# A change to a kernel

A Trainium2 kernel in raw Bass for eight cores. Each change is traced through the code before it is run; then its result is given, and at the end why.

## The inputs

From the reference program:

~~~python
kernel_name = 'mk_conv_seq_d2_conv_nchw192_9d1003'
~~~

The reference program's inputs, by name, type and shape, before any split over the cores:

~~~text
x: float32 [4, 192, 128, 128]
L0_conv_g1: float32 [192]
L0_conv_b1: float32 [192]
L0_conv_w_qkv: float32 [576, 192, 1, 1]
L0_conv_w_dw: float32 [576, 1, 3, 3]
L0_conv_temp: float32 [6, 1, 1]
L0_conv_w_head: float32 [6, 6, 3, 3]
L0_conv_w_proj: float32 [192, 192, 1, 1]
L0_conv_g2: float32 [192]
L0_conv_b2: float32 [192]
L0_conv_w_fc1: float32 [384, 192]
L0_conv_b_fc1: float32 [384]
L0_conv_w_fc2: float32 [192, 384]
L0_conv_b_fc2: float32 [192]
L0_conv_w_sa: float32 [1, 192, 3, 3]
L0_conv_b_sa: float32 [1]
L1_conv_ln_w: float32 [192]
L1_conv_ln_b: float32 [192]
L1_conv_in_proj_w: float32 [384, 192]
L1_conv_conv_w: float32 [192, 1, 3, 3]
L1_conv_conv_b: float32 [192]
L1_conv_x_proj_w: float32 [4, 20, 192]
L1_conv_dt_proj_w: float32 [4, 192, 12]
L1_conv_dt_proj_b: float32 [4, 192]
L1_conv_A_log: float32 [4, 192, 4]
L1_conv_Ds: float32 [4, 192]
L1_conv_out_norm_w: float32 [192]
L1_conv_out_norm_b: float32 [192]
L1_conv_out_proj_w: float32 [192, 192]
~~~

## The kernel

This version passes the check below. Parts that the changes do not touch are left out, as marked.

~~~python
import concourse.bass as bass
from concourse import mybir
from contextlib import ExitStack
import numpy as np
FP32 = mybir.dt.float32
BF16 = mybir.dt.bfloat16
FP32R = mybir.dt.float32r
ALU = mybir.AluOpType
ACT = mybir.ActivationFunctionType
AXX = mybir.AxisListType.X
B, C, HH, WW = 1, 192, 128, 128
CORES, IMAGES = 8, 4
L = HH * WW
P = 96
ROWS = 4
NPX = ROWS * WW
CHUNKS = HH // ROWS
HEADS, HD = 6, 32
HID = 384
TAPS = [(dy, dx) for dy in range(3) for dx in range(3)]
PLANE = (HH + 2) * (WW + 2)
LN_EPS = 1e-5
DMA = 16
# ... lines 24 to 29 left out
        self.pairs = b * (CHUNKS // 2) + self.half
# ... lines 31 to 33 left out
        self.is_first = known and self.s == 0
        self.is_real = not known or 0 <= self.s < CHUNKS
        self.is_last = known and self.s == CHUNKS
        self.is_convolved = self.is_real or self.is_last
    def back(self, k):
        return Chunk(self.b, self.j, self.i - k)
# ... lines 40 to 52 left out
def attention_statistics(nc, d):
    with ExitStack() as ctx:
        def sb(name, shape, dt=FP32):
            return ctx.enter_context(nc.sbuf_tensor("a_" + name, shape, dt))
        def ps(name, shape):
            return ctx.enter_context(nc.psum_tensor("a_" + name, shape, FP32))
# ... lines 59 to 61 left out
        def sem(name):
            sems.append(nc.alloc_semaphore("a_" + name))
            return sems[-1]
        PRODS = 6
# ... lines 66 to 68 left out
        ln_gb = sb("ln_gb", [P, 2, 2])
        wqkv = sb("wqkv", [P, 2, 3 * C])
        wdw = sb("wdw", [P, 6, 9])
# ... lines 72 to 77 left out
        consts = sb("consts", [P, 2])
# ... lines 79 to 83 left out
        rstd = sb("rstd", [P, 2, NPX])
        x1 = [sb(f"x1{p}", [P, 2, NPX]) for p in range(2)]
        raw = [sb(f"raw{p}", [P, 4, ROWS + 2, WW + 2]) for p in range(2)]
        v_raw = [sb(f"v_raw{p}", [P, 2, NPX]) for p in range(2)]
        zeros = sb("zeros", [P, WW])
        prod = [sb(f"prod{i}", [P, ROWS + 2, WW]) for i in range(PRODS)]
# ... lines 90 to 109 left out
        stat_ps = ps("stat_ps", [P, NPX])
# ... lines 111 to 136 left out
        ln_done = sem("ln_done")
        r_ready = sem("r_ready")
        xr_done = sem("xr_done")
# ... lines 140 to 146 left out
        conv_seq = sem("conv_seq")
        prod_ready = sem("prod_ready")
        add_seq = sem("add_seq")
# ... lines 150 to 159 left out
        VTAPS, PTAPS, PSUMS = 27, 9, 8
# ... lines 161 to 165 left out
        LATE = 5
# ... lines 167 to 247 left out
            def add(k, t):
                pool.wait_ge(prod_ready, k.c * PTAPS + t + 1)
                if t == 1:
                    if k.c >= 2:
                        pool.wait_ge(qt_ready, k.c * 2 - 2)
                    first = prod[(k.c * PTAPS) % PRODS][:]
                else:
                    pool.wait_ge(add_seq, k.c * PSUMS + t - 1)
                    first = qc[k.p][:]
                nc.gpsimd.tensor_tensor(qc[k.p][:], first, prod[(k.c * PTAPS + t) % PRODS][:], ALU.add).then_inc(add_seq, 1)
# ... lines 258 to 272 left out
        def _(dve):
# ... lines 274 to 278 left out
            def conv(k, tiles, op0, row=0):
                done = k.c * VTAPS + op0
                for t, (dy, dx) in enumerate(TAPS):
                    for h, (src, out) in enumerate(tiles):
                        window = raw[k.p][:, src, dy + row:dy + ROWS, dx:dx + WW]
                        w = wdw[:, src, t:t + 1]
                        if t == 0:
                            ins = nc.vector.tensor_scalar(out, window, w, None, ALU.mult)
                        else:
                            dve.wait_ge(conv_seq, done + len(tiles) * (t - 1) + h + 1)
                            ins = nc.vector.scalar_tensor_tensor(out, window, w, out, ALU.mult, ALU.add)
                        ins.then_inc(conv_seq, 1)
# ... lines 291 to 327 left out
            def step(k):
                now, older = k.back(1), k.back(3)
# ... lines 330 to 411 left out
        def _(act):
            act.wait_ge(w_ready, 2)
            def square(k):
                act.wait_ge(xc_ready, k.q + 1)
                act.wait_ge(sq_summed, k.q)
                nc.scalar.activation(sq[:], xc[k.p][:], ACT.Square).then_inc(sq_ready, 1)
            def deviation(k):
                act.wait_ge(var_ready, k.q + 1)
                act.wait_ge(xr_done, k.q)
                nc.scalar.activation(rstd[:, 0], stat_ps[:], ACT.Ln, bias=consts[:, 0:1]).then_inc(ln_done, 1)
                act.wait_ge(ln_done, k.q + 1)
                nc.scalar.activation(rstd[:, 1], rstd[:, 0], ACT.Exp, scale=-0.5, bias=consts[:, 1:2]).then_inc(r_ready, 1)
# ... lines 424 to 430 left out
            def take_qkv(k, tiles):
# ... lines 432 to 436 left out
                for t in tiles:
# ... lines 438 to 441 left out
                    else:
                        act.wait_ge(v_stored[k.p], k.pairs * DMA)
                        nc.scalar.copy(v_raw[k.p][:, t - 4], qkv_ps[t % 2][:]).then_inc(qkv_evac, 1)
# ... lines 445 to 448 left out
            def take_q(k, i):
                act.wait_ge(gram_done, k.c)
                act.wait_ge(qt_ready, k.c * 2 + i + 1)
                nc.scalar.copy(qkt[:, 2 * i:2 * i + 2, :, 0, :], qt_ps[i][:]).then_inc(qt_evac, 1)
            def take_k(k, i):
                act.wait_ge(kt_ready, k.c * 2 + i + 1)
                nc.scalar.copy(qkt[:, 2 * i:2 * i + 2, :, 1, :], kt_ps[:]).then_inc(kt_evac, 1)
            def product(k, t):
                if t == 0:
                    act.wait_ge(raw_ready, k.c + 1)
                chunk, tap = divmod(k.c * PTAPS + t - PRODS, PTAPS)
                if chunk >= 0:
                    act.wait_ge(add_seq, chunk * PSUMS + max(tap, 1))
                dy, dx = TAPS[t]
                out = prod[(k.c * PTAPS + t) % PRODS]
                nc.scalar.activation(out[:, 0:ROWS], raw[k.p][:, 1, dy:dy + ROWS, dx:dx + WW], ACT.Identity,
                                     scale=wdw[:, 1, t:t + 1], bias=consts[:, 1:2])
                nc.scalar.activation(out[:, ROWS:ROWS + 2], raw[k.p][:, 0, dy + 1:dy + 3, dx:dx + WW], ACT.Identity,
                                     scale=wdw[:, 0, t:t + 1], bias=consts[:, 1:2]).then_inc(prod_ready, 1)
            def square_k(k):
                act.wait_ge(conv_seq, k.c * VTAPS + 18)
                rows = slice(1 if k.is_first else 0, 1 if k.is_last else ROWS)
                for h in range(2):
                    if k.c or h:
                        act.wait_ge(square_seq, k.c * 2 + h)
                    ins = nc.scalar.activation(k_squares[:, rows], kc[k.p][:, h, rows], ACT.Square,
                                               accum_out=k_sums[:, h, k.c:k.c + 1])
                    ins.then_inc(square_seq, 1)
                act.wait_ge(square_seq, k.c * 2 + 2)
                act.sem_inc(k_squared, 1)
            def step(k):
                older = k.back(3)
                def products(lo, hi):
                    for n in range(lo, hi):
                        if older.is_convolved:
                            product(older, n)
# ... lines 485 to 515 left out
            def end(b):
# ... lines 517 to 519 left out
                nc.scalar.activation(nks[:], nk[:], ACT.Sqrt, bias=consts[:, 1:2]).then_inc(fin_s, 1)
# ... lines 521 to 529 left out
        def _(pe):
# ... lines 531 to 540 left out
            def q_transpose(k, i):
                pe.wait_ge(qt_evac, k.c * 2)
                pe.wait_ge(add_seq, (k.c + 1) * PSUMS)
# ... lines 544 to 546 left out
                if i == 1:
                    pe.wait_ge(conv_seq, (k.c + 1) * VTAPS)
                    last = nc.tensor.transpose(qt_ps[i][:, 1, 0], q_low[k.p][:, 0], ident[:])
                last.then_inc(qt_ready, 1)
            def k_transpose(k, i):
                pe.wait_ge(conv_seq, k.c * VTAPS + 18)
# ... lines 553 to 557 left out
            def gram(k):
# ... lines 559 to 561 left out
                for n, r in enumerate(rows):
                    for h in range(2):
                        last = nc.tensor.matmul(gram_ps[:, h, 0:2 * P], qkt[:, r, h, 0], qkt[:, r, h],
                                                start=k.is_first and n == 0, stop=True, skip_group_check=True)
                last.then_inc(gram_done, 1)
            def qkv(k, tiles):
                pe.wait_ge(x1_ready, k.q + 1)
                for t in tiles:
# ... lines 570 to 574 left out
            def mean(k):
                pe.wait_ge(x_summed, k.q + 1)
                pe.wait_ge(r_ready, k.q)
                nc.tensor.matmul(stat_ps[:], mean_w[:], x_sum[:], start=True, stop=True).then_inc(mu_ready, 1)
            def variance(k):
                pe.wait_ge(sq_summed, k.q + 1)
                nc.tensor.matmul(stat_ps[:], mean_w[:], sq_sum[:], start=True, stop=True).then_inc(var_ready, 1)
            def start(b):
                pe.wait_ge(img_done, b)
            def step(k):
# ... lines 585 to 590 left out
                if k.is_real:
                    mean(k)
# ... lines 593 to 600 left out
            def end(b):
# ... lines 602 to 608 left out
                for o in range(2):
                    for n, (h, dx) in enumerate((h, dx) for h in range(2) for dx in range(3)):
                        last = nc.tensor.matmul(conv_ps[:, o], head_conv[:, h, dx, o * P:(o + 1) * P],
                                                s_pad[:, h, dx:dx + HD], start=(n == 0), stop=(n == 5))
# ... lines 613 to 617 left out
            image_loop(pe, step, LATE, start, end)
def attention_and_mlp(nc, d):
    with ExitStack() as ctx:
        def sb(name, shape, dt=FP32):
            return ctx.enter_context(nc.sbuf_tensor("b_" + name, shape, dt))
        def ps(name, shape):
            return ctx.enter_context(nc.psum_tensor("b_" + name, shape, FP32))
        sems = []
        ctx.callback(nc.all_engine_barrier)
        ctx.callback(nc.clear_and_free_semaphores, sems)
# ... lines 628 to 634 stand in the diff
        b1 = sb("b1", [128, 3])
        w1_high, w1_low = sb("w1_high", [P, 2, HID], FP32R), sb("w1_low", [P, 2, HID], FP32R)
        w2_high, w2_low = sb("w2_high", [128, 3, C], FP32R), sb("w2_low", [128, 3, C], FP32R)
        w2 = sb("w2", [128, 3, C])
        b2 = sb("b2", [P, 2])
        wsa = sb("wsa", [P, 2, 9])
        consts = sb("consts", [P, 2])
        zeros = sb("zeros", [9 * PLANE // 1300, 1300])
        mt = sb("mt", [P, 2, C])
# ... lines 644 to 650 stand in the diff
        xg = [sb(f"xg{p}", [P, 2, NPX]) for p in range(2)]
# ... lines 652 to 669 stand in the diff
        mt_loaded = sem("mt_loaded")
        xv_loaded = [sem(f"xv_loaded{p}") for p in range(2)]
        x2_stored = [sem(f"x2_stored{p}") for p in range(2)]
# ... lines 673 to 680 stand in the diff
        x2_ready = sem("x2_ready")
        mu_ready = sem("mu_ready")
        xc_ready = sem("xc_ready")
        sq_ready = sem("sq_ready")
# ... lines 685 to 697 stand in the diff
        y_ready = sem("y_ready")
        y_gelu = sem("y_gelu")
        taps_ready = sem("taps_ready")
        taps_copied = sem("taps_copied")
        loads = [(ln_gb, d["ln2_gb"]), (w1, d["w1"]), (b1, d["b1"]), (w2, d["w2"]), (b2, d["b2"]), (wsa, d["wsa"]), (wdw, d["wdw"])]
        x1v, vv, x2v, yv = (d[k].rearrange("b (h p) n -> b p h n", h=2) for k in ("x1", "v", "x2", "y"))
        planes = d["planes"][:, 0:9 * PLANE].rearrange("b (t r c) -> b t r c", t=9, c=WW + 2)
        TOTAL = B * CHUNKS
        class Turn:
            def __init__(self, j, i, b=0):
                self.j, self.i, self.p, self.b = j, i, i % 2, b
                self.q = 2 * j + i
                self.pairs = j + i // 2
                known = isinstance(j, int)
                self.is_first = known and self.q == 0
# ... lines 713 to 719 stand in the diff
            for j in range(2, CHUNKS // 2):
                step(Turn(j, 0))
                step(Turn(j, 1))
            for b in range(1, B):
# ... lines 724 to 726 left out
            for i in range(LATE):
                step(Turn(0, TOTAL + i))
        block = ctx.enter_context(nc.Block())
        @block.sync
        def _(sp):
            def load(b, s, p, waits=True):
# ... lines 733 to 735 left out
                sp.dma_start(x1[p][:], x1v[b, :, :, px]).then_inc(xv_loaded[p], DMA)
                rows = bass.ds(s * NPX, (ROWS + 2) * WW)
                for h in range(2):
                    sp.dma_start(raw[p][:, h, :, 1:WW + 1],
                                 vv[b, :, h, rows].rearrange("p (r w) -> p r w", w=WW)).then_inc(xv_loaded[p], DMA)
# ... lines 741 to 743 left out
            def store_y(b, s, p):
                sp.wait_ge(y_gelu, (b * CHUNKS + s + 1) * 2)
                sp.dma_start(yv[b, :, :, bass.ds(s * NPX, NPX)], y[p][:]).then_inc(y_stored[p], DMA)
            def store_taps(b, s, p):
                sp.wait_ge(taps_copied, b * CHUNKS + s + 1)
                sp.dma_start(planes[b, :, bass.ds(s * ROWS + 1, ROWS), 1:WW + 1],
                             taps[p][:].rearrange("t (r w) -> t r w", w=WW)).then_inc(taps_stored[p], DMA)
            def place(b, s, first):
                if isinstance(s, int) and s < 0:
                    return None if first else (b - 1, s + CHUNKS)
                if isinstance(s, int) and s >= CHUNKS:
                    return b + 1, s - CHUNKS
                return b, s
            def step(b, s, p, first, last):
# ... lines 758 to 769 stand in the diff
                for s in range(4):
                    step(b, s, s % 2, first, last)
                for j in range(2, CHUNKS // 2 - 1):
                    for p in range(2):
                        step(b, j * 2 + p, p, first, last)
                for s in (CHUNKS - 2, CHUNKS - 1):
                    step(b, s, s % 2, first, last)
# ... lines 777 to 779 left out
                sp.dma_start(dst[:], src).then_inc(w_loaded, DMA)
            load(0, 1, 1, waits=False)
            for b in range(B):
# ... lines 783 to 793 stand in the diff
                sp.wait_ge(taps_stored[p], DMA * B * CHUNKS // 2)
        @block.gpsimd
        def _(pool):
            nc.gpsimd.memset(zeros[:], 0.0)
            nc.gpsimd.memset(mean_w[:], 1.0 / C)
            nc.gpsimd.memset(consts[:, 0:1], LN_EPS)
            for p in range(2):
                nc.gpsimd.memset(raw[p][:, :, :, 0:1], 0.0)
                nc.gpsimd.memset(raw[p][:, :, :, WW + 1:WW + 2], 0.0)
            nc.gpsimd.memset(consts[:, 1:2], 0.0).then_inc(w_ready, 1)
            def sum_squares(k):
                pool.wait_ge(sq_ready, k.q + 1)
                pool.wait_ge(var_ready, k.q)
                nc.gpsimd.tensor_tensor(sq_sum[:], sq[:, 0], sq[:, 1], ALU.add).then_inc(sq_summed, 1)
            def sum_x2(k):
# ... lines 809 to 842 stand in the diff
            nc.vector.tensor_tensor(w1_low[:], w1[:], w1_high[:].bitcast(FP32), ALU.subtract)
            nc.vector.tensor_tensor(w2_low[:], w2[:], w2_high[:].bitcast(FP32), ALU.subtract).then_inc(w_split, 1)
# ... lines 845 to 851 stand in the diff
                dve.wait_ge(xv_loaded[k.p], (k.pairs + 1) * IN_DMAS * DMA)
                dve.wait_ge(o_ready, k.q + 1)
                dve.wait_ge(x2_stored[k.p], k.pairs * DMA)
                if not k.is_first:
                    dve.wait_ge(x2_summed, k.q - 1)
                nc.vector.tensor_tensor(x2[k.p][:], x1[k.p][:], o_ps[:], ALU.add).then_inc(x2_ready, 1)
# ... lines 858 to 939 stand in the diff
                nc.scalar.activation(sq[:], xn[k.p][:], ACT.Square).then_inc(sq_ready, 1)
# ... lines 941 to 1009 stand in the diff
                nc.tensor.matmul(stat_ps[:], mean_w[:], sq_sum[:], start=True, stop=True).then_inc(var_ready, 1)
# ... lines 1011 to 1017 stand in the diff
                        last = nc.tensor.matmul(o_ps[:, o], mt[:, h, P * o:P * o + P], v[k.p][:, h].rearrange("p r w -> p (r w)"),
                                                start=(h == 0), stop=(h == 1))
# ... lines 1020 to 1054 stand in the diff
def gate_and_scan_inputs(nc, d):
    with ExitStack() as ctx:
        def sb(name, shape, dt=FP32):
            return ctx.enter_context(nc.sbuf_tensor("c_" + name, shape, dt))
        def ps(name, shape):
            return ctx.enter_context(nc.psum_tensor("c_" + name, shape, FP32))
# ... lines 1061 to 1063 left out
        def sem(name):
            sems.append(nc.alloc_semaphore("c_" + name))
            return sems[-1]
        mean_w = sb("mean_w", [P, P])
        ones = sb("ones", [P, P])
        ln_gb = sb("ln_gb", [P, 2, 2])
# ... lines 1070 to 1074 left out
        consts = sb("consts", [P, 2])
# ... lines 1076 to 1079 left out
        taps = [sb(f"taps{p}", [P, NPX]) for p in range(2)]
        gate = sb("gate", [P, NPX])
        x4 = [sb(f"x4{p}", [P, 2, NPX]) for p in range(2)]
        xn = [sb(f"xn{p}", [P, 2, NPX]) for p in range(2)]
        xg = [sb(f"xg{p}", [P, 2, NPX]) for p in range(2)]
# ... lines 1085 to 1087 left out
        prod = [sb(f"prod{p}", [P, 2, ROWS, WW]) for p in range(2)]
        rstd = sb("rstd", [P, 2, NPX])
        raw = [sb(f"raw{p}", [P, 2, ROWS + 2, WW + 2]) for p in range(2)]
        zeros = sb("zeros", [P, WW])
        acc = [sb(f"acc{p}", [P, 2, ROWS, WW]) for p in range(2)]
        sz = [sb(f"sz{p}", [P, 2, NPX]) for p in range(2)]
        u = [sb(f"u{p}", [P, 2, ROWS, WW]) for p in range(2)]
        xd = [sb(f"xd{p}", [NDT + NBC, NPX]) for p in range(2)]
        u_back = [sb(f"u_back{p}", [P, ROWS, WW]) for p in range(2)]
        gate_ps = ps("gate_ps", [P, NPX])
        mean_ps = ps("mean_ps", [P, NPX])
        var_ps = ps("var_ps", [P, NPX])
        xz_ps = [ps(f"xz_ps{t}", [P, NPX]) for t in range(4)]
        xd_ps = ps("xd_ps", [P, NPX])
# ... lines 1102 to 1107 left out
        bias_ready = sem("bias_ready")
# ... lines 1109 to 1111 left out
        prod_ready = sem("prod_ready")
# ... lines 1113 to 1122 left out
        ln_done = sem("ln_done")
        r_ready = sem("r_ready")
        xg_ready = sem("xg_ready")
# ... lines 1126 to 1132 left out
        conv_seq = sem("conv_seq")
# ... lines 1134 to 1137 left out
        IN_DMAS, U_DMAS = 5, 4
        VTAPS = 16
        loads = [(ln_gb, d["ln3_gb"]), (w_in, d["w_in"]), (cw, d["cw"]), (cb, d["cb"]), (w_x, d["w_x"]), (b_sa, d["b_sa"])]
        x2v, yv, x4v, zv, uv = (d[k].rearrange("b (h p) n -> b p h n", h=2) for k in ("x2", "y", "x4", "sz", "u"))
        LATE = 5
        block = ctx.enter_context(nc.Block())
        @block.sync
        def _(sp):
# ... lines 1146 to 1166 left out
            def store_u(k):
                lo, hi = 1 if k.is_first else 0, 1 if k.is_last else ROWS
# ... lines 1169 to 1172 left out
                sp.dma_start(uv[b, :, :, px], u[p][:, :, lo:hi, :].rearrange("p h r w -> p h (r w)")).then_inc(u_stored[p], DMA)
                sp.wait_ge(u_turned, k.c + 1)
                last = L - (k.s * NPX + (lo - 1) * WW)
                sp.dma_start(d["u_reversed"][:, last - (hi - lo) * WW:last],
                             u_back[p][LANES - P:P, ROWS - hi:ROWS - lo, :].rearrange("c r w -> c (r w)")).then_inc(u_stored[p], DMA)
# ... lines 1178 to 1203 left out
            for p in range(2):
                sp.wait_ge(x4_stored[p], DMA * B * CHUNKS // 2)
                sp.wait_ge(z_stored[p], DMA * B * CHUNKS // 2)
                sp.wait_ge(u_stored[p], DMA * U_DMAS * B * (CHUNKS // 2 + 1 - p))
        @block.gpsimd
        def _(pool):
# ... lines 1210 to 1220 left out
            def clear(rows):
                z = zeros[:, None, None, :].to_broadcast(rows.shape)
                nc.gpsimd.tensor_tensor(rows, z, z, ALU.add).then_inc(zeros_ready, 1)
            def add_last_tap(k):
                pool.wait_ge(prod_ready, k.c + 1)
                pool.wait_ge(conv_seq, k.c * VTAPS + VTAPS)
                nc.gpsimd.tensor_tensor(acc[k.p][:], acc[k.p][:], prod[k.p][:], ALU.add).then_inc(tail_added, 1)
# ... lines 1228 to 1232 left out
            def sum_squares(k):
                pool.wait_ge(sq_ready, k.q + 1)
                pool.wait_ge(var_ready, k.q)
                nc.gpsimd.tensor_tensor(sq_sum[:], sq[:, 0], sq[:, 1], ALU.add).then_inc(sq_summed, 1)
# ... lines 1237 to 1270 left out
        def _(dve):
# ... lines 1272 to 1279 left out
            def conv(k, lo, hi):
                if lo == 0:
                    dve.wait_ge(raw_ready, k.c + 1)
                    dve.wait_ge(u_ready, k.c - 1) if not k.is_first else dve.wait_ge(u_ready, k.c)
                for i in range(lo, hi):
                    (dy, dx), h, t = TAPS[i // 2], i % 2, i // 2
                    window = raw[k.p][:, h, dy:dy + ROWS, dx:dx + WW]
                    w = cw[:, h, t:t + 1]
                    if t == 0:
                        ins = nc.vector.tensor_scalar(acc[k.p][:, h], window, w, None, ALU.mult)
                    else:
                        dve.wait_ge(conv_seq, k.c * VTAPS + i - 1)
                        ins = nc.vector.scalar_tensor_tensor(acc[k.p][:, h], window, w, acc[k.p][:, h], ALU.mult, ALU.add)
                    ins.then_inc(conv_seq, 1)
# ... lines 1294 to 1311 left out
            def step(k):
                now, older = k.back(1), k.back(3)
# ... lines 1314 to 1325 left out
        def _(act):
# ... lines 1327 to 1329 left out
            def square(k):
                act.wait_ge(xc_ready, k.q + 1)
                act.wait_ge(sq_summed, k.q)
                nc.scalar.activation(sq[:], xn[k.p][:], ACT.Square).then_inc(sq_ready, 1)
# ... lines 1334 to 1337 left out
            def deviation(k):
                nc.scalar.preload_act_table_set("natural_log_exp_and_others")
                act.wait_ge(var_ready, k.q + 1)
                act.wait_ge(xg_ready, k.q)
                nc.scalar.activation(rstd[:, 0], var_ps[:], ACT.Ln, bias=consts[:, 0:1]).then_inc(ln_done, 1)
                act.wait_ge(ln_done, k.q + 1)
                nc.scalar.activation(rstd[:, 1], rstd[:, 0], ACT.Exp, scale=-0.5, bias=consts[:, 1:2]).then_inc(r_ready, 1)
# ... lines 1345 to 1357 left out
            def take_x(k):
                for t in range(2):
                    act.wait_ge(xz_ready, k.q * 4 + t + 1)
                    nc.scalar.activation(raw[k.p][:, t, 2:ROWS + 2, 1:WW + 1],
                                         xz_ps[t][:].rearrange("p (r w) -> p r w", w=WW), ACT.Identity,
                                         bias=bias_in[:, t:t + 1]).then_inc(x_evac, 1)
                act.wait_ge(x_evac, k.q * 2 + 2)
                act.sem_inc(raw_ready, 1)
            def last_tap(k):
                act.wait_ge(raw_ready, k.c + 1)
                act.wait_ge(tail_added, k.c if k.is_first else k.c - 1)
                dy, dx = TAPS[8]
                for h in range(2):
                    last = nc.scalar.activation(prod[k.p][:, h], raw[k.p][:, h, dy:dy + ROWS, dx:dx + WW], ACT.Identity,
                                                scale=cw[:, h, 8:9], bias=consts[:, 1:2])
# ... lines 1373 to 1438 left out
            def mean(k):
                pe.wait_ge(x4_summed, k.q + 1)
                pe.wait_ge(xc_ready, k.q)
                nc.tensor.matmul(mean_ps[:], mean_w[:], x4_sum[:], start=True, stop=True).then_inc(mu_ready, 1)
# ... lines 1443 to 1471 left out
ORDER_ROWS = 2 * 2 * STATES
def split_and_turn(nc, d):
    with ExitStack() as ctx:
        def sb(name, shape, dt=FP32):
            return ctx.enter_context(nc.sbuf_tensor("t_" + name, shape, dt))
# ... lines 1477 to 1479 left out
        def sem(name):
            sems.append(nc.alloc_semaphore("t_" + name))
            return sems[-1]
# ... lines 1483 to 1570 left out
UNIT = 512
# ... lines 1572 to 1575 left out
LANES = 128
# ... lines 1577 to 1586 left out
        self.both, self.columns, self.direction, self.reverse, _ = passes[o]
        order = passes[o][-1]
        self.first = k == order[0]
# ... lines 1590 to 1622 left out
    tiles = [[(True, False, 0, False, forward), (True, True, 1, False, forward)],
             [(False, False, 2, True, backward), (False, True, 1, False, forward),
              (False, True, 3, True, backward), (False, False, 0, False, range(OUT_UNITS))]]
# ... lines 1626 to 1630 left out
        x.gives, x.begun, x.added, x.products = gives, begun, added, products
# ... lines 1632 to 1642 left out
def selective_scans(nc, d):
    with ExitStack() as ctx:
        def sb(name, shape, dt=FP32):
            return ctx.enter_context(nc.sbuf_tensor("d_" + name, shape, dt))
        def ps(name, shape):
            return ctx.enter_context(nc.psum_tensor("d_" + name, shape, FP32))
# ... lines 1649 to 1651 left out
        def sem(name):
            sems.append(nc.alloc_semaphore("d_" + name))
            return sems[-1]
        ROW_RANK = 3 * 2 * STATES
        DT_PARTS, BC_PARTS = 4, 2
# ... lines 1657 to 1686 left out
        y_ps = ps("y_ps", [LANES, UNIT])
# ... lines 1688 to 2121 left out
def output_projection(nc, d, stored):
    with ExitStack() as ctx:
        def sb(name, shape, dt=FP32):
            return ctx.enter_context(nc.sbuf_tensor("e_" + name, shape, dt))
        def ps(name, shape):
            return ctx.enter_context(nc.psum_tensor("e_" + name, shape, FP32))
# ... lines 2128 to 2130 left out
        def sem(name):
            sems.append(nc.alloc_semaphore("e_" + name))
            return sems[-1]
        mean_w = sb("mean_w", [P, P])
        ln_gb = sb("ln_gb", [P, 2, 2])
        w_out = sb("w_out", [P, 2, C])
        consts = sb("consts", [P, 2])
# ... lines 2138 to 2147 left out
        rstd = sb("rstd", [P, 2, NPX])
        stat_ps = [ps(f"stat_ps{i}", [P, NPX]) for i in range(2)]
# ... lines 2150 to 2160 left out
        ln_done = sem("ln_done")
        r_ready = sem("r_ready")
        yr_done = sem("yr_done")
        yz_ready = sem("yz_ready")
        o_ready = sem("o_ready")
        out_ready = sem("out_ready")
        CHUNKS = HH // ROWS // 2
        TOTAL = B * CHUNKS
# ... lines 2169 to 2178 left out
            def back(self, k):
                return Chunk(self.j, self.i - k)
# ... lines 2181 to 2290 left out
            def deviation(k):
                act.wait_ge(var_ready, k.q + 1)
                act.wait_ge(yr_done, k.q)
                nc.scalar.activation(rstd[:, 0], stat_ps[1][:], ACT.Ln, bias=consts[:, 0:1]).then_inc(ln_done, 1)
                act.wait_ge(ln_done, k.q + 1)
                nc.scalar.activation(rstd[:, 1], rstd[:, 0], ACT.Exp, scale=-0.5, bias=consts[:, 1:2]).then_inc(r_ready, 1)
            def square(k):
                act.wait_ge(yc_ready, k.q + 1)
                act.wait_ge(sq_summed, k.q)
                nc.scalar.activation(sq[:], yn[k.p][:], ACT.Square).then_inc(sq_ready, 1)
# ... lines 2301 to 2320 left out
            def mean(k):
                pe.wait_ge(y_summed, k.q + 1)
                pe.wait_ge(yc_ready, k.q)
                nc.tensor.matmul(stat_ps[0][:], mean_w[:], y_sum[:], start=True, stop=True).then_inc(mu_ready, 1)
# ... lines 2325 to 2338 left out
def layout(inputs):
    a = {k: np.asarray(v) for k, v in inputs.items()}
    C, P = 192, 96
# ... lines 2342 to 2453 left out
~~~

## The check

Each version is built for the chip and then run in the instruction-level simulator with its race detector on. The run must end, and the outputs must be finite and agree with the reference within bounds. A version can fail by a data race, a semaphore race, a deadlock, NaN or inf, wrong values, a read of memory that it has not written, or a refusal by the build. The simulator fills memory that was never written with NaN and refuses most reads of bytes that still belong to an earlier tile.

## Change 1, to the kernel above

~~~diff
--- before.py
+++ after.py
@@ -628,7 +628,7 @@
         def sem(name):
             sems.append(nc.alloc_semaphore("b_" + name))
             return sems[-1]
-        PRODS, VTAPS, PTAPS, PSUMS, IN_DMAS = 6, 9, 9, 8, 3
+        VTAPS, IN_DMAS = 18, 3
         mean_w = sb("mean_w", [P, P])
         ln_gb = sb("ln_gb", [P, 2, 2])
         w1 = sb("w1", [P, 2, HID])
@@ -644,7 +644,6 @@
         x1 = [sb(f"x1{p}", [P, 2, NPX]) for p in range(2)]
         wdw = sb("wdw", [P, 6, 9])
         raw = [sb(f"raw{p}", [P, 2, ROWS + 2, WW + 2]) for p in range(2)]
-        prod = [sb(f"prod{i}", [P, ROWS, WW]) for i in range(PRODS)]
         v = [sb(f"v{p}", [P, 2, ROWS, WW]) for p in range(2)]
         x2 = [sb(f"x2{p}", [P, 2, NPX]) for p in range(2)]
         xn = [sb(f"xn{p}", [P, 2, NPX]) for p in range(2)]
@@ -652,18 +651,21 @@
         x2_sum = sb("x2_sum", [P, NPX])
         sq = sb("sq", [P, 2, NPX])
         sq_sum = sb("sq_sum", [P, NPX])
-        rstd = sb("rstd", [P, 2, NPX])
+        log_var = sb("log_var", [P, NPX])
         xg_high = [sb(f"xg_high{p}", [P, 2, NPX], FP32R) for p in range(2)]
         xg_low = [sb(f"xg_low{p}", [P, 2, NPX], FP32R) for p in range(2)]
-        hid = sb("hid", [128, 3, NPX])
-        hid_high, hid_low = sb("hid_high", [128, 3, NPX], FP32R), sb("hid_low", [128, 3, NPX], FP32R)
+        hid = [sb(f"hid{p}", [128, 3, NPX]) for p in range(2)]
+        hid_high = [sb(f"hid_high{p}", [128, 3, NPX], FP32R) for p in range(2)]
+        hid_low = [sb(f"hid_low{p}", [128, 3, NPX], FP32R) for p in range(2)]
         y = [sb(f"y{p}", [P, 2, NPX]) for p in range(2)]
         taps = [sb(f"taps{p}", [9, NPX]) for p in range(2)]
         o_ps = ps("o_ps", [P, 2, NPX])
         stat_ps = ps("stat_ps", [P, NPX])
-        h_ps = [ps(f"h_ps{p}", [128, NPX]) for p in range(2)]
-        y_ps = [ps(f"y_ps{p}", [P, NPX]) for p in range(2)]
-        taps_ps = ps("taps_ps", [9, NPX])
+        acc_ps = [ps(f"acc_ps{h}", [P, ROWS, WW]) for h in range(2)]
+        mlp_ps = [ps(f"mlp_ps{i}", [128, NPX]) for i in range(3)]
+        y_ps = mlp_ps[0][0:P, :]
+        h_ps = [mlp_ps[1], mlp_ps[2], mlp_ps[1]]
+        taps_ps = mlp_ps[2][0:9, :]
         w_loaded = sem("w_loaded")
         w_ready = sem("w_ready")
         border_zero = sem("border_zero")
@@ -673,8 +675,8 @@
         y_stored = [sem(f"y_stored{p}") for p in range(2)]
         taps_stored = [sem(f"taps_stored{p}") for p in range(2)]
         conv_seq = sem("conv_seq")
-        prod_ready = sem("prod_ready")
-        add_seq = sem("add_seq")
+        bias_ready = sem("bias_ready")
+        w1_folded = sem("w1_folded")
         x2_summed = sem("x2_summed")
         sq_summed = sem("sq_summed")
         o_ready = sem("o_ready")
@@ -685,13 +687,11 @@
         var_ready = sem("var_ready")
         ln_done = sem("ln_done")
         r_ready = sem("r_ready")
-        xr_done = sem("xr_done")
         w_high = sem("w_high")
         w_split = sem("w_split")
         xg_done = sem("xg_done")
         xg_high_ready = sem("xg_high_ready")
         xg_ready = sem("xg_ready")
-        h_high = sem("h_high")
         h_split = sem("h_split")
         h_ready = sem("h_ready")
         h_gelu = sem("h_gelu")
@@ -713,7 +713,7 @@
                 self.is_real = not known or 0 <= self.q < TOTAL
             def back(self, k):
                 return Turn(self.j, self.i - k, self.b)
-        LATE = 3
+        LATE = 4
         def turns(eng, step):
             for i in range(4):
                 step(Turn(0, i))
@@ -758,12 +758,12 @@
                 store_x2(b, s, p)
                 if not (last and isinstance(s, int) and s + 2 >= CHUNKS):
                     load(*place(b, s + 2, first), p)
+                at = place(b, s - 4, first)
+                if at:
+                    store_taps(*at, p)
                 at = place(b, s - 3, first)
                 if at:
-                    store_taps(*at, 1 - p)
-                at = place(b, s - 2, first)
-                if at:
-                    store_y(*at, p)
+                    store_y(*at, 1 - p)
             def image(b, first=False, last=False):
                 sp.wait_ge(o_ready, b * CHUNKS)
                 sp.dma_start(mt[:], d["mt"][b]).then_inc(mt_loaded, DMA)
@@ -783,11 +783,10 @@
                 sp.dma_start(d["planes"][b, 0:9 * PLANE].rearrange("(p n) -> p n", n=1300), zeros[:]).then_inc(border_zero, DMA)
             sp.wait_ge(border_zero, DMA * B)
             image(0, first=True, last=True)
-            store_taps(B - 1, CHUNKS - 3, 1)
-            store_y(B - 1, CHUNKS - 2, 0)
-            store_taps(B - 1, CHUNKS - 2, 0)
-            store_y(B - 1, CHUNKS - 1, 1)
-            store_taps(B - 1, CHUNKS - 1, 1)
+            for s in range(CHUNKS, CHUNKS + LATE):
+                store_taps(B - 1, s - 4, s % 2)
+                if s - 3 < CHUNKS:
+                    store_y(B - 1, s - 3, (s - 3) % 2)
             for p in range(2):
                 sp.wait_ge(x2_stored[p], DMA * B * CHUNKS // 2)
                 sp.wait_ge(y_stored[p], DMA * B * CHUNKS // 2)
@@ -809,34 +808,41 @@
                 pool.wait_ge(x2_ready, k.q + 1)
                 pool.wait_ge(mu_ready, k.q)
                 nc.gpsimd.tensor_tensor(x2_sum[:], x2[k.p][:, 0], x2[k.p][:, 1], ALU.add).then_inc(x2_summed, 1)
-            def add(k, t):
-                pool.wait_ge(prod_ready, k.q * PTAPS + t + 1)
-                if t == 1:
-                    if k.q >= 2:
-                        pool.wait_ge(o_ready, k.q - 1)
-                    first = prod[(k.q * PTAPS) % PRODS][:]
-                else:
-                    pool.wait_ge(add_seq, k.q * PSUMS + t - 1)
-                    first = v[k.p][:, 1]
-                nc.gpsimd.tensor_tensor(v[k.p][:, 1], first, prod[(k.q * PTAPS + t) % PRODS][:], ALU.add).then_inc(add_seq, 1)
-            def adds(k, lo, hi):
-                if k.is_real:
-                    for t in range(lo, hi):
-                        add(k, t)
+            def split_xg_low(k):
+                pool.wait_ge(xg_high_ready, k.q + 1)
+                if k.q >= 2:
+                    pool.wait_ge(h_ready, k.q * 3 - 3)
+                nc.gpsimd.tensor_tensor(xg_low[k.p][:], xg[k.p][:], xg_high[k.p][:].bitcast(FP32),
+                                        ALU.subtract).then_inc(xg_ready, 1)
+            def split_hid_low(k, t):
+                pool.wait_ge(h_gelu, k.q * 3 + t + 1)
+                if k.q >= 2:
+                    pool.wait_ge(y_ready, k.q * 2 - 2)
+                nc.gpsimd.tensor_tensor(hid_low[k.p][:, t], hid[k.p][:, t], hid_high[k.p][:, t].bitcast(FP32),
+                                        ALU.subtract).then_inc(h_split, 1)
             def step(k):
-                if k.is_first:
-                    adds(k, 1, 9)
                 if k.back(1).is_real:
                     sum_squares(k.back(1))
-                adds(k.back(-1), 1, 3)
+                if k.back(2).is_real:
+                    split_hid_low(k.back(2), 0)
                 if k.is_real:
                     sum_x2(k)
-                adds(k.back(-1), 3, 9)
+                for t in (1, 2):
+                    if k.back(2).is_real:
+                        split_hid_low(k.back(2), t)
+                if k.back(1).is_real:
+                    split_xg_low(k.back(1))
             turns(pool, step)
         @block.vector
         def _(dve):
             dve.wait_ge(w_loaded, DMA * len(loads))
             dve.wait_ge(w_ready, 1)
+            dve.wait_ge(bias_ready, 1)
+            nc.vector.tensor_tensor(b1[:], b1[:], mlp_ps[0][:, 0:3], ALU.add)
+            for h in range(2):
+                last = nc.vector.tensor_scalar(w1[:, h], w1[:, h], ln_gb[:, h, 0:1], None, ALU.mult)
+            last.then_inc(w1_folded, 1)
+            dve.wait_ge(w1_folded, 1)
             nc.vector.tensor_copy(w1_high[:], w1[:])
             nc.vector.tensor_copy(w2_high[:], w2[:]).then_inc(w_high, 1)
             dve.wait_ge(w_high, 1)
@@ -845,7 +851,7 @@
             def center(k):
                 dve.wait_ge(mu_ready, k.q + 1)
                 dve.wait_ge(x2_ready, k.q + 1)
-                dve.wait_ge(xg_ready, k.q)
+                dve.wait_ge(xg_done, k.q)
                 mu = stat_ps[:].unsqueeze(1).broadcast_to([P, 2, NPX])
                 nc.vector.tensor_tensor(xn[k.p][:], x2[k.p][:], mu, ALU.subtract).then_inc(xc_ready, 1)
             def add_x1(k):
@@ -858,82 +864,59 @@
             def normalize(k):
                 dve.wait_ge(r_ready, k.q + 1)
                 dve.wait_ge(xc_ready, k.q + 1)
-                r = rstd[:, 1:2, :].broadcast_to([P, 2, NPX])
-                nc.vector.tensor_tensor(xn[k.p][:], xn[k.p][:], r, ALU.mult).then_inc(xr_done, 1)
-                dve.wait_ge(xr_done, k.q + 1)
-                for h in range(2):
-                    last = nc.vector.tensor_scalar(xg[k.p][:, h], xn[k.p][:, h], ln_gb[:, h, 0:1], ln_gb[:, h, 1:2],
-                                                   ALU.mult, ALU.add)
-                last.then_inc(xg_done, 1)
-            def split_xg_high(k):
-                dve.wait_ge(xg_done, k.q + 1)
-                if not k.is_first:
-                    dve.wait_ge(h_ready, k.q * 3 - 3)
-                nc.vector.tensor_copy(xg_high[k.p][:], xg[k.p][:]).then_inc(xg_high_ready, 1)
-            def split_xg_low(k):
-                dve.wait_ge(xg_high_ready, k.q + 1)
-                nc.vector.tensor_tensor(xg_low[k.p][:], xg[k.p][:], xg_high[k.p][:].bitcast(FP32),
-                                        ALU.subtract).then_inc(xg_ready, 1)
-            def split_hid(k, t):
-                if not k.is_real:
-                    return
-                dve.wait_ge(h_gelu, k.q * 3 + t + 1)
-                dve.wait_ge(y_ready, k.q * 2)
-                nc.vector.tensor_copy(hid_high[:, t], hid[:, t]).then_inc(h_high, 1)
-                dve.wait_ge(h_high, k.q * 3 + t + 1)
-                nc.vector.tensor_tensor(hid_low[:, t], hid[:, t], hid_high[:, t].bitcast(FP32),
-                                        ALU.subtract).then_inc(h_split, 1)
+                if k.q >= 2:
+                    dve.wait_ge(xg_ready, k.q - 1)
+                r = stat_ps[:].unsqueeze(1).broadcast_to([P, 2, NPX])
+                nc.vector.tensor_tensor(xg[k.p][:], xn[k.p][:], r, ALU.mult).then_inc(xg_done, 1)
             def conv(k, lo, hi):
                 if not k.is_real:
                     return
                 for t in range(lo, hi):
                     dy, dx = TAPS[t]
-                    window = raw[k.p][:, 0, dy:dy + ROWS, dx:dx + WW]
-                    w = wdw[:, 4, t:t + 1]
-                    if t == 0:
-                        dve.wait_ge(xv_loaded[k.p], (k.pairs + 1) * IN_DMAS * DMA)
-                        if k.q >= 2:
-                            dve.wait_ge(o_ready, k.q - 1)
-                        ins = nc.vector.tensor_scalar(v[k.p][:, 0], window, w, None, ALU.mult)
-                    else:
-                        dve.wait_ge(conv_seq, k.q * VTAPS + t)
-                        ins = nc.vector.scalar_tensor_tensor(v[k.p][:, 0], window, w, v[k.p][:, 0], ALU.mult, ALU.add)
-                    ins.then_inc(conv_seq, 1)
+                    for h in range(2):
+                        window = raw[k.p][:, h, dy:dy + ROWS, dx:dx + WW]
+                        w = wdw[:, 4 + h, t:t + 1]
+                        if k.q or t:
+                            dve.wait_ge(conv_seq, k.q * VTAPS + 2 * (t - 1) + h + 1)
+                        if t == 0:
+                            dve.wait_ge(xv_loaded[k.p], (k.pairs + 1) * IN_DMAS * DMA)
+                            ins = nc.vector.tensor_scalar(acc_ps[h][:], window, w, None, ALU.mult)
+                        else:
+                            if t == 8 and k.q >= 2:
+                                dve.wait_ge(o_ready, k.q - 1)
+                            ins = nc.vector.scalar_tensor_tensor(v[k.p][:, h] if t == 8 else acc_ps[h][:], window, w,
+                                                                 acc_ps[h][:], ALU.mult, ALU.add)
+                        ins.then_inc(conv_seq, 1)
             def copy_taps(k):
                 dve.wait_ge(taps_ready, k.q + 1)
                 dve.wait_ge(taps_stored[k.p], k.pairs * DMA)
-                nc.vector.tensor_copy(taps[k.p][:], taps_ps[:]).then_inc(taps_copied, 1)
+                nc.vector.tensor_copy(taps[k.p][:], taps_ps).then_inc(taps_copied, 1)
             def step(k):
                 if k.is_first:
                     conv(k, 0, 9)
-                conv(k.back(-1), 0, 1)
-                split_hid(k.back(2), 0)
                 if k.back(1).is_real:
                     center(k.back(1))
-                split_hid(k.back(2), 1)
-                conv(k.back(-1), 1, 2)
-                split_hid(k.back(2), 2)
-                conv(k.back(-1), 2, 4)
+                conv(k.back(-1), 0, 3)
                 if k.is_real:
                     add_x1(k)
+                conv(k.back(-1), 3, 5)
                 if k.back(1).is_real:
                     normalize(k.back(1))
-                if k.back(1).is_real:
-                    split_xg_high(k.back(1))
-                if k.back(1).is_real:
-                    split_xg_low(k.back(1))
-                conv(k.back(-1), 4, 9)
-                if k.back(3).is_real:
-                    copy_taps(k.back(3))
+                conv(k.back(-1), 5, 9)
+                if k.back(4).is_real:
+                    copy_taps(k.back(4))
             turns(dve, step)
         @block.scalar
         def _(act):
             act.wait_ge(w_ready, 1)
             act.wait_ge(w_loaded, DMA * len(loads))
+            act.wait_ge(w1_folded, 1)
             def gelu_h(k, t):
-                act.wait_ge(h_split, k.q * 3)
+                if k.q >= 2:
+                    act.wait_ge(y_ready, k.q * 2 - 2)
                 act.wait_ge(h_ready, k.q * 3 + t + 1)
-                nc.scalar.activation(hid[:, t], h_ps[t % 2][:], ACT.Gelu, bias=b1[:, t:t + 1]).then_inc(h_gelu, 1)
+                nc.scalar.activation(hid_high[k.p][:, t], h_ps[t][:], ACT.Gelu, bias=b1[:, t:t + 1])
+                nc.scalar.activation(hid[k.p][:, t], h_ps[t][:], ACT.Gelu, bias=b1[:, t:t + 1]).then_inc(h_gelu, 1)
             def square(k):
                 act.wait_ge(xc_ready, k.q + 1)
                 act.wait_ge(sq_summed, k.q)
@@ -941,69 +924,65 @@
             def deviation(k):
                 nc.scalar.preload_act_table_set("natural_log_exp_and_others")
                 act.wait_ge(var_ready, k.q + 1)
-                act.wait_ge(xr_done, k.q)
-                nc.scalar.activation(rstd[:, 0], stat_ps[:], ACT.Ln, bias=consts[:, 0:1]).then_inc(ln_done, 1)
+                nc.scalar.activation(log_var[:], stat_ps[:], ACT.Ln, bias=consts[:, 0:1]).then_inc(ln_done, 1)
                 act.wait_ge(ln_done, k.q + 1)
-                nc.scalar.activation(rstd[:, 1], rstd[:, 0], ACT.Exp, scale=-0.5, bias=consts[:, 1:2]).then_inc(r_ready, 1)
+                nc.scalar.activation(stat_ps[:], log_var[:], ACT.Exp, scale=-0.5, bias=consts[:, 1:2]).then_inc(r_ready, 1)
+            def split_xg_high(k):
+                act.wait_ge(xg_done, k.q + 1)
+                if k.q >= 2:
+                    act.wait_ge(h_ready, k.q * 3 - 3)
+                nc.scalar.copy(xg_high[k.p][:], xg[k.p][:]).then_inc(xg_high_ready, 1)
             def gelu_y(k, h):
                 act.wait_ge(y_stored[k.p], k.pairs * DMA)
                 if not k.is_first:
                     act.wait_ge(taps_ready, k.q - 1)
                 act.wait_ge(y_ready, k.q * 2 + h + 1)
-                nc.scalar.activation(y[k.p][:, h], y_ps[h][:], ACT.Gelu, bias=b2[:, h:h + 1]).then_inc(y_gelu, 1)
-            def products(k, lo, hi):
-                if not k.is_real:
-                    return
-                for t in range(lo, hi):
-                    if t == 0:
-                        act.wait_ge(xv_loaded[k.p], (k.pairs + 1) * IN_DMAS * DMA)
-                    chunk, tap = divmod(k.q * PTAPS + t - PRODS, PTAPS)
-                    if chunk >= 0:
-                        act.wait_ge(add_seq, chunk * PSUMS + max(tap, 1))
-                    dy, dx = TAPS[t]
-                    nc.scalar.activation(prod[(k.q * PTAPS + t) % PRODS][:], raw[k.p][:, 1, dy:dy + ROWS, dx:dx + WW],
-                                         ACT.Identity, scale=wdw[:, 5, t:t + 1], bias=consts[:, 1:2]).then_inc(prod_ready, 1)
+                nc.scalar.activation(y[k.p][:, h], y_ps, ACT.Gelu, bias=b2[:, h:h + 1]).then_inc(y_gelu, 1)
             def step(k):
-                old, following = k.back(2), k.back(-1)
-                if k.is_first:
-                    products(k, 0, 9)
-                for t in range(3):
-                    if old.is_real:
-                        gelu_h(old, t)
-                    if t:
-                        products(following, t - 1, t)
-                if k.back(1).is_real:
-                    square(k.back(1))
-                products(following, 2, 3)
-                if k.back(1).is_real:
-                    deviation(k.back(1))
-                if k.back(1).is_real or old.is_real:
+                late, old, now = k.back(3), k.back(2), k.back(1)
+                if now.is_real:
+                    square(now)
+                if late.is_real:
+                    gelu_y(late, 0)
+                if old.is_real:
+                    gelu_h(old, 0)
+                if now.is_real:
+                    deviation(now)
                     nc.scalar.preload_act_table_set("gelu_and_others")
-                products(following, 3, 6)
                 if old.is_real:
-                    gelu_y(old, 0)
-                products(following, 6, 7)
+                    gelu_h(old, 1)
+                if late.is_real:
+                    gelu_y(late, 1)
                 if old.is_real:
-                    gelu_y(old, 1)
-                products(following, 7, 9)
+                    gelu_h(old, 2)
+                if now.is_real:
+                    split_xg_high(now)
+            nc.scalar.preload_act_table_set("gelu_and_others")
             turns(act, step)
         @block.tensor
         def _(pe):
             pe.wait_ge(w_ready, 1)
             pe.wait_ge(w_loaded, DMA * len(loads))
-            def fc1(k, tiles):
-                pe.wait_ge(w_split, 1)
+            for t in range(3):
+                for h in range(2):
+                    last = nc.tensor.matmul(mlp_ps[0][:, t:t + 1], w1[:, h, 128 * t:128 * t + 128], ln_gb[:, h, 1:2],
+                                            start=(h == 0), stop=(h == 1))
+            last.then_inc(bias_ready, 1)
+            pe.wait_ge(w_split, 1)
+            def fc1(k, t):
                 pe.wait_ge(xg_ready, k.q + 1)
-                for t in tiles:
-                    pe.wait_ge(h_gelu, k.q * 3 + t - 1 if t >= 2 else k.q * 3)
-                    for h in range(2):
-                        for n, (w, x) in enumerate(((w1_high, xg_high), (w1_high, xg_low), (w1_low, xg_high))):
-                            last = nc.tensor.matmul(h_ps[t % 2][:], w[:, h, 128 * t:128 * t + 128], x[k.p][:, h],
-                                                    start=(h == 0 and n == 0), stop=(h == 1 and n == 2))
-                    last.then_inc(h_ready, 1)
+                if t == 1:
+                    pe.wait_ge(taps_copied, k.q - 2) if k.q >= 3 else None
+                else:
+                    pe.wait_ge(h_gelu, k.q * 3 + (1 if t == 2 else 0))
+                for h in range(2):
+                    for n, (w, x) in enumerate(((w1_high, xg_high), (w1_high, xg_low), (w1_low, xg_high))):
+                        last = nc.tensor.matmul(h_ps[t][:], w[:, h, 128 * t:128 * t + 128], x[k.p][:, h],
+                                                start=(h == 0 and n == 0), stop=(h == 1 and n == 2))
+                last.then_inc(h_ready, 1)
             def mean(k):
                 pe.wait_ge(x2_summed, k.q + 1)
-                pe.wait_ge(r_ready, k.q)
+                pe.wait_ge(xg_done, k.q)
                 nc.tensor.matmul(stat_ps[:], mean_w[:], x2_sum[:], start=True, stop=True).then_inc(mu_ready, 1)
             def variance(k):
                 pe.wait_ge(sq_summed, k.q + 1)
@@ -1011,7 +990,6 @@
             def attend(k):
                 pe.wait_ge(mt_loaded, (k.b + 1) * DMA)
                 pe.wait_ge(conv_seq, (k.q + 1) * VTAPS)
-                pe.wait_ge(add_seq, (k.q + 1) * PSUMS)
                 pe.wait_ge(x2_ready, k.q)
                 for o in range(2):
                     for h in range(2):
@@ -1020,35 +998,40 @@
                 last.then_inc(o_ready, 1)
             def fc2(k, h):
                 pe.wait_ge(h_split, k.q * 3 + 3)
-                pe.wait_ge(y_gelu, k.q * 2)
+                pe.wait_ge(y_gelu, k.q * 2 + h)
                 for t in range(3):
                     for n, (w, x) in enumerate(((w2_high, hid_high), (w2_high, hid_low), (w2_low, hid_high))):
-                        last = nc.tensor.matmul(y_ps[h][:], w[:, t, P * h:P * h + P], x[:, t],
+                        last = nc.tensor.matmul(y_ps, w[:, t, P * h:P * h + P], x[k.p][:, t],
                                                 start=(t == 0 and n == 0), stop=(t == 2 and n == 2))
                 last.then_inc(y_ready, 1)
             def gate_taps(k):
-                pe.wait_ge(taps_copied, k.q)
+                if k.q:
+                    pe.wait_ge(taps_copied, k.q)
+                pe.wait_ge(h_gelu, min(k.q + 2, TOTAL - 1) * 3 + 2)
                 for h in range(2):
                     pe.wait_ge(y_gelu, k.q * 2 + h + 1)
-                    last = nc.tensor.matmul(taps_ps[:], wsa[:, h], y[k.p][:, h], start=(h == 0), stop=(h == 1))
+                    last = nc.tensor.matmul(taps_ps, wsa[:, h], y[k.p][:, h], start=(h == 0), stop=(h == 1))
                 last.then_inc(taps_ready, 1)
             def step(k):
-                old = k.back(2)
-                if old.is_real:
-                    fc1(old, range(0, 2))
-                if k.back(1).is_real:
-                    mean(k.back(1))
-                if old.is_real:
-                    fc1(old, range(2, 3))
+                late, old = k.back(3), k.back(2)
                 if k.is_real:
                     attend(k)
+                if late.is_real:
+                    fc2(late, 0)
+                if old.is_real:
+                    fc1(old, 0)
                 if k.back(1).is_real:
                     variance(k.back(1))
-                if k.back(3).is_real:
-                    gate_taps(k.back(3))
                 if old.is_real:
-                    fc2(old, 0)
-                    fc2(old, 1)
+                    fc1(old, 1)
+                if late.is_real:
+                    fc2(late, 1)
+                if old.is_real:
+                    fc1(old, 2)
+                if k.back(4).is_real:
+                    gate_taps(k.back(4))
+                if k.is_real:
+                    mean(k)
             turns(pe, step)
 DIRS, RANK, STATES = 4, 12, 4
 NDT, NBC = DIRS * RANK, DIRS * 2 * STATES
~~~

### Trace

1. The hunks, in order.
 - Constants: `VTAPS, IN_DMAS = 18, 3`; `prod` goes.
 - Buffers: `rstd` becomes `log_var`; `hid`, `hid_high` and `hid_low` are doubled. PSUM gains `acc_ps` ×2 and `mlp_ps` ×3, with `y_ps` on bank 0, `h_ps` on 1, 2, 1 and `taps_ps` on 2.
 - Semaphores: `bias_ready`, `w1_folded` in; `prod_ready`, `add_seq`, `xr_done`, `h_high` out. `LATE` = 4.
 - SP: `store_taps` at s-4, `store_y` at s-3.
 - Pool: adds out, `split_xg_low` and `split_hid_low` in.
 - DVE: fold of gamma and beta, `normalize` without gamma, `conv` through PSUM for both halves.
 - ACT: two Gelus per tile, Exp into `stat_ps`, `split_xg_high`.
 - PE: bias matmuls, and a new order for fc1, fc2, taps and mean.

2. Space. PSUM: `o_ps` 2, `stat_ps` 1, `acc_ps` 2, `mlp_ps` 3, so 8 of 8 banks. SBUF change: -12288 -2048 +18432 = +4096 bytes. The phase sums to about 153 KB per partition, far below 208 KiB.

3. Setup. PE writes `mlp_ps[0][:, t:t+1]`, each column a closed pair start/stop. A later start clears only the bank's bits, and finished columns keep their data. DVE waits `bias_ready`, adds to `b1` (one PSUM input), scales `w1`, increments `w1_folded`, waits on it, then casts. Could PE read `w1` while it is scaled? `dve.wait_ge(bias_ready, 1)` closes that. ACT reads `b1` after `w1_folded`, and PE touches `mlp_ps[0]` again only after `w_split`. Algebra: w1ᵀ(γ·x·r + β) + b1 equals (γw1)ᵀ(x·r) + (b1 + w1ᵀβ), and the unscaled w1 is used for the bias. `w1_low` subtracts from the folded `w1`.

4. Conv. Wait value is 18q + 2(t-1) + h + 1. For q=0, t=1, h=0 it is 1, the count after tap 0 half 0 (half 1 has count 2, and its wait is 2). For q=1, t=0 the values are 17 and 18, the two tap-8 reads of `acc_ps` in turn 0. For q=31, t=8, h=1: 558+14+1+1 = 574, that is tap 7 half 1 (558+16). Tap 8 writes `v[k.p]` after `o_ready` ≥ q-1, which is attend(q-2). The operands are one SBUF tensor, one PSUM tensor and a pointer scalar, all at partition 0, so the limit of one PSUM tensor input in the Trainium skill's PSUM page holds. `attend` waits 18(q+1), all taps of both halves.

5. Reload of `raw`. ACT no longer reads it. The waits in `load` are left out, but `store_x2(b, s, p)` precedes the load of s+2. A store of x2 needs `x2_ready`, hence `o_ready` ≥ s+1, hence every tap of s. The body of `store_x2` is not printed either.

6. `stat_ps`. Chain for turn q: mean waits `xg_done` ≥ q (normalize q-1 has read r); center reads mu; square, sum and variance follow through `sq_summed`; Ln reads; `ln_done`; Exp overwrites the bank; `r_ready`; normalize reads. Does the Ln of q overwrite `log_var` under the Exp of q-1? `var_ready` q+1 lies behind mean q, behind `xg_done` q, behind `r_ready` q. Ordered. The removed `xr_done` wait is covered by the same chain. Matmuls there use start=True, so the ACT write does not accumulate.

7. `mlp_ps[1]`. fc1(q,0) waits `h_gelu` 3q; fc1(q,2) waits 3q+1. Each increment sits on the second Gelu of the pair, and the ACT queue is strict FIFO, so the first read is behind it.

8. `mlp_ps[2]`, shared by fc1(q,1) and taps. PE step k runs fc1(k-2,1), then gate_taps(k-4).
 - k=4: gate_taps(0) waits `h_gelu` 2·3+2 = 8, so gelu_h(2,1) has read. k=5: fc1(3,1) waits `taps_copied` ≥ 1, turn 0 copied.
 - q=1 and q=2 have no taps before them; fc1(q,0) waits 3 and 6, covering gelu_h(q-1,1).
 - Tail: gate_taps(29), (30) and (31) wait 31·3+2 = 95, which gelu_h(31,1) reaches. gate_taps(31) runs in step 35, the last one with LATE=4. `taps_copied` ≥ q separates successive taps.

9. `mlp_ps[0]`: fc2(q,h) waits `y_gelu` 2q+h, so gelu_y of the preceding half has read the bank. `y[k.p]` is rewritten after `taps_ready` ≥ q-1, that is gate_taps(q-2), and after `y_stored`.

10. Doubled buffers. gelu_h(q) for q≥2 waits `y_ready` 2q-2, which is fc2(q-2,1); that had waited `h_split` 3(q-2)+3, so Pool's reads are done too. `split_hid_low` has the same wait. `xg_high` and `xg_low` wait `h_ready` 3q-3, fc1(q-2,2), itself behind `xg_ready` q-1. `xg` is rewritten after `xg_ready` ≥ q-1, which includes ACT's read through `xg_high_ready`. Pool operands are all SBUF. The Trainium skill does not say how ACT or Pool rounds an FP32R output; the low part subtracts whatever high was stored, so the sum stays close.

11. Deadlock, step k middle. From step k-1: mu(k-1), conv(k), xg_ready(k-1), h_split(k-3). PE: attend(k), fc2(k-3,0), fc1(k-2,0) start at once. DVE centers k-1; ACT squares; Pool sums; PE variance(k-1). ACT takes gelu_y(k-3,0), gelu_h(k-2,0), deviation. Would Pool's `split_hid_low(k-2,0)` ahead of `sum_x2(k)` close a loop? It needs gelu_h(k-2,0), which needs fc1(k-2,0) and, ahead of it on ACT, square(k-1) and gelu_y(k-3,0), but not sum_x2(k). fc1(k-2,1) needs copy_taps(k-5) from DVE step k-1. Then gelu_h 1, fc2(k-3,1), gelu_y 1, fc1(k-2,2), gelu_h 2, split_xg_high after normalize(k-1). gate_taps(k-4) needs gelu_h(k-2,1); mean(k) needs normalize(k-1) and sum_x2(k), neither of which needs mean(k). No cycle.

12. SP. Step s loads s+2 before it blocks on taps s-4, which DVE step s gives; DVE step s needs only load s+1. Parities: s-4 is p, s-3 is 1-p. Tail s = 32..35 stores taps 28..31 and y 29..31; step 31 stored taps 27 and y 28. Nothing is missed or doubled.

13. Activation tables. Gelu is loaded before the turns and after each deviation; Ln and Exp run in their own set. Square was already run in the gelu set, and copy is in every set.

14. Weighing. No place leads to a failure in the printed lines. The riskiest new access is the sharing of `mlp_ps[2]` by fc1 and the taps; `pe.wait_ge(h_gelu, min(k.q + 2, TOTAL - 1) * 3 + 2)` together with `pe.wait_ge(taps_copied, k.q - 2)` closes it. Residual doubt lies in FP32R writes by ACT and Pool and in the unprinted SP lines. The forecast is that it passes.

Verdict before the run: it passes the check (chance of passing: 87 in 100).

### Result

The version passed the check. It also gave the right result on a Trainium2 chip.

## Why change 1 passed

A near version failed with a data race:

~~~text
PsumBankConflict: PSUM bank conflict (core 0): PE WRITE(b_mlp_ps2) and the earlier DVE READ(b_mlp_ps2) both use PSUM bank 7, partitions 0-31, and nothing orders them: the earlier instruction is DVE instruction #1804 and engine PE is only synchronized with DVE instructions through #1803.
Prior Instruction I-11073 : DVE TensorCopy wait:S[b_taps_stored1]>=224 out=[dt.float32@b_taps1_set:[[512, 9], [1, 512]]] in=[dt.float32@b_mlp_ps2_set:[[512, 9], [1, 512]]]  update:S[b_taps_copied]++1
[cut]
~~~

From that version to this one:

~~~diff
--- before.py
+++ after.py
@@ -1006,4 +1006,6 @@
                 last.then_inc(y_ready, 1)
             def gate_taps(k):
+                if k.q:
+                    pe.wait_ge(taps_copied, k.q)
                 pe.wait_ge(h_gelu, min(k.q + 2, TOTAL - 1) * 3 + 2)
                 for h in range(2):
~~~

The easiest place to break is the bank of `mlp_ps[2]`, where fc1 tile 1 and the taps both write. The near version lacks only `if k.q:` / `pe.wait_ge(taps_copied, k.q)` in `gate_taps`, and its run failed on that bank.

The message names a DVE TensorCopy that waits for `taps_stored1` at 224. 224 = 14·16, so `k.pairs` is 14 on parity 1: `copy_taps` of turn 29. The message does not name the PE instruction. The printed order does: `copy_taps` of turn 29 waits for `gate_taps(29)`, the last fc1 tile 1 (turn 31) runs before that in the same PE step, and the next PE write to the bank is the matmul of `gate_taps(30)`.

Up to turn 29 a line common to both versions gives cover: `fc1(q+2, 1)` runs earlier in the same PE step and waits `taps_copied` ≥ q. For turn 30 that would be fc1 of turn 32, which does not exist. The waits left there, `h_gelu` at 95 and `y_gelu`, say nothing of DVE's copy.

With the added line `gate_taps(30)` waits for 30 and `gate_taps(31)` for 31, so each preceding copy has ended. The wait adds no cycle: `copy_taps(q-1)` itself waits only for the taps of q-1 and a store slot, and it stands in DVE's step q+3, one step before PE's step q+4 with `gate_taps(q)`.

The rule comes from the message and the PSUM page: two engines on one bank and quadrant must be ordered. That page reports `PSUM_COLLISION` on a chip; no chip run of the near version is shown.

The trace in hindsight. The forecast was right. Step 8 decided it, with "`taps_copied` ≥ q separates successive taps" and the tail turns 29 to 31 counted. It did not note that this wait is needed only for turns 30 and 31. Step 14 is false where it says that the `h_gelu` wait of `gate_taps` together with the `taps_copied` wait of fc1 closes the sharing: the near version has both lines and still fails.

Step 11 is false in one entry: it takes "xg_ready(k-1)" from step k-1, beside entries that name turns. Pool splits turn k-1 in step k. Step k-1 gives turn k-2, a count of k-1, which is what fc1(k-2,0) needs, so the result stands.

The result settles the doubts on FP32R outputs from ACT and Pool. Steps 5 and 12 leaned on `store_x2` and `load` bodies that are left out.

To carry over. When two users are made to share a PSUM bank, check each write against the last read by the other engine, and check the drain turns separately, where a wait made by the other user's later turns no longer runs.
